# Start-up of the edge-aggregation phase: line length and trailing rows, eight more pre-gathered rows, and the interleaving of degree-weight lookups with the first one-hots

A Trainium2 kernel in Tile, reviewed for correctness before it was run.

## The reference

~~~python
import numpy as np
import jax
import jax.numpy as jnp
def _softmax(x, axis=-1):
    return jax.nn.softmax(x, axis=axis)
def _gelu(x):
    return jax.nn.gelu(x, approximate=True)
def _silu(x):
    return jax.nn.silu(x)
def _sigmoid(x):
    return jax.nn.sigmoid(x)
def _layernorm(x, axis=-1, eps=1e-05):
    m = jnp.mean(x, axis=axis, keepdims=True)
    v = jnp.var(x, axis=axis, keepdims=True)
    return (x - m) / jnp.sqrt(v + eps)
def _scatter_add(tgt, idx, src, axis=0):
    return tgt.at[idx].add(src)
def _segment_sum(src, seg, n):
    return jax.ops.segment_sum(src, seg, n)
kernel_name = 'mk_gnn_resnorm_d1_gnn_r8_d3ed68'
def setup_inputs(seed: int=0):
    np.random.seed(seed)
    _w = jnp.asarray
    def _rec_inputs():
        import jax
        import jax.numpy as jnp
        _gk = jax.random.key(seed)
        x = -0.0002928 + 1 * jax.random.normal(jax.random.fold_in(_gk, 1), (12500, 256), jnp.float32)
        _s = jax.random.randint(jax.random.fold_in(_gk, 2), (100000,), 0, 12500, jnp.int32)
        _d = jax.random.randint(jax.random.fold_in(_gk, 3), (100000,), 0, 12500, jnp.int32)
        _loop = jnp.arange(12500, dtype=jnp.int32)
        src = jnp.concatenate([_s, _d, _loop])
        dst = jnp.concatenate([_d, _s, _loop])
        _o = jnp.argsort(dst, stable=True)
        src = src[_o]
        dst = dst[_o]
        return (x, src, dst)
    x, src, dst = _rec_inputs()
    def _L0_gnn_setup():
        import jax, jax.numpy as jnp
        import numpy as np
        N_NODES = 2048
        N_EDGES = 32768
        D_IN = 256
        D = 256
        H = 512
        E = 64
        TOP_K = 2
        CAP = 1024
        BN_EPS = 1e-05
        def _moe_ff(x, Wg, bg, w1, b1, w2, b2):
            N = x.shape[0]
            logits = x @ Wg + bg
            vals, idx = jax.lax.top_k(logits, TOP_K)
            gates = jax.nn.softmax(vals, axis=-1)
            e_flat = idx.reshape(-1)
            g_flat = gates.reshape(-1)
            tok = jnp.arange(N * TOP_K) // TOP_K
            order = jnp.argsort(e_flat)
            e_s, tok_s, g_s = (e_flat[order], tok[order], g_flat[order])
            counts = jnp.bincount(e_flat, length=E)
            offs = jnp.concatenate([jnp.zeros((1,), counts.dtype), jnp.cumsum(counts)[:-1]])
            rank = jnp.arange(N * TOP_K) - offs[e_s]
            valid = rank < CAP
            slot = jnp.where(valid, e_s * CAP + rank, E * CAP)
            buf = jnp.zeros((E * CAP + 1, D), x.dtype).at[slot].set(x[tok_s])
            h = buf[:E * CAP].reshape(E, CAP, D)
            h1 = jax.nn.gelu(jnp.einsum('ecd,edh->ech', h, w1) + b1[:, None, :], approximate=False)
            h2 = jnp.einsum('ech,ehd->ecd', h1, w2) + b2[:, None, :]
            out_buf = h2.reshape(E * CAP, D)
            y_s = jnp.where(valid[:, None], out_buf[jnp.minimum(slot, E * CAP - 1)], 0.0)
            return jnp.zeros((N, D), x.dtype).at[tok_s].add(g_s[:, None] * y_s)
        def _forward(feats, W_gc, b_gc, W_res, b_res, Wg, bg, w1, b1, w2, b2, gamma, beta, src, dst):
            n = feats.shape[0]
            ones = jnp.ones((src.shape[0],), feats.dtype)
            deg_out = jnp.clip(jax.ops.segment_sum(ones, src, num_segments=n), 1.0)
            deg_in = jnp.clip(jax.ops.segment_sum(ones, dst, num_segments=n), 1.0)
            h = feats * jax.lax.rsqrt(deg_out)[:, None]
            m = jax.ops.segment_sum(h[src], dst, num_segments=n) * jax.lax.rsqrt(deg_in)[:, None]
            gc = m @ W_gc + b_gc
            x = gc + (feats @ W_res + b_res)
            core = _moe_ff(x, Wg, bg, w1, b1, w2, b2)
            y = x + core
            mean = jnp.mean(y, axis=0)
            var = jnp.mean((y - mean) ** 2, axis=0)
            return (y - mean) * jax.lax.rsqrt(var + BN_EPS) * gamma + beta
        key = jax.random.key(seed)
        ks = jax.random.split(key, 16)
        s = lambda d: 1.0 / np.sqrt(d)
        inp = {'feats': jax.random.normal(ks[0], (N_NODES, D_IN), jnp.float32), 'W_gc': jax.random.normal(ks[1], (D_IN, D), jnp.float32) * s(D_IN), 'b_gc': jnp.zeros((D,), jnp.float32), 'W_res': jax.random.normal(ks[2], (D_IN, D), jnp.float32) * s(D_IN), 'b_res': jnp.zeros((D,), jnp.float32), 'Wg': jax.random.normal(ks[3], (D, E), jnp.float32) * s(D), 'bg': jnp.zeros((E,), jnp.float32), 'w1': jax.random.normal(ks[4], (E, D, H), jnp.float32) * s(D), 'b1': jnp.zeros((E, H), jnp.float32), 'w2': jax.random.normal(ks[5], (E, H, D), jnp.float32) * s(H), 'b2': jnp.zeros((E, D), jnp.float32), 'gamma': jnp.ones((D,), jnp.float32), 'beta': jnp.zeros((D,), jnp.float32), 'src': jax.random.randint(ks[6], (N_EDGES,), 0, N_NODES), 'dst': jax.random.randint(ks[7], (N_EDGES,), 0, N_NODES)}
        return inp
    _L0_gnn_all = _L0_gnn_setup()
    _L0_gnn_in = {k: v for k, v in _L0_gnn_all.items() if k in ('W_gc', 'b_gc', 'W_res', 'b_res', 'Wg', 'bg', 'w1', 'b1', 'w2', 'b2', 'gamma', 'beta')}
    del _L0_gnn_all
    return {'x': x, 'src': src, 'dst': dst, 'L0_gnn_W_gc': _L0_gnn_in['W_gc'], 'L0_gnn_b_gc': _L0_gnn_in['b_gc'], 'L0_gnn_W_res': _L0_gnn_in['W_res'], 'L0_gnn_b_res': _L0_gnn_in['b_res'], 'L0_gnn_Wg': _L0_gnn_in['Wg'], 'L0_gnn_bg': _L0_gnn_in['bg'], 'L0_gnn_w1': _L0_gnn_in['w1'], 'L0_gnn_b1': _L0_gnn_in['b1'], 'L0_gnn_w2': _L0_gnn_in['w2'], 'L0_gnn_b2': _L0_gnn_in['b2'], 'L0_gnn_gamma': _L0_gnn_in['gamma'], 'L0_gnn_beta': _L0_gnn_in['beta']}
def reference(x, src, dst, L0_gnn_W_gc, L0_gnn_b_gc, L0_gnn_W_res, L0_gnn_b_res, L0_gnn_Wg, L0_gnn_bg, L0_gnn_w1, L0_gnn_b1, L0_gnn_w2, L0_gnn_b2, L0_gnn_gamma, L0_gnn_beta):
    import jax
    import jax.numpy as jnp
    def _L0_gnn_ref(feats, W_gc, b_gc, W_res, b_res, Wg, bg, w1, b1, w2, b2, gamma, beta, src, dst):
        import jax, jax.numpy as jnp
        import numpy as np
        N_NODES = 2048
        N_EDGES = 32768
        D_IN = 256
        D = 256
        H = 512
        E = 64
        TOP_K = 2
        CAP = 1024
        BN_EPS = 1e-05
        def _moe_ff(x, Wg, bg, w1, b1, w2, b2):
            N = x.shape[0]
            logits = x @ Wg + bg
            vals, idx = jax.lax.top_k(logits, TOP_K)
            gates = jax.nn.softmax(vals, axis=-1)
            e_flat = idx.reshape(-1)
            g_flat = gates.reshape(-1)
            tok = jnp.arange(N * TOP_K) // TOP_K
            order = jnp.argsort(e_flat)
            e_s, tok_s, g_s = (e_flat[order], tok[order], g_flat[order])
            counts = jnp.bincount(e_flat, length=E)
            offs = jnp.concatenate([jnp.zeros((1,), counts.dtype), jnp.cumsum(counts)[:-1]])
            rank = jnp.arange(N * TOP_K) - offs[e_s]
            valid = rank < CAP
            slot = jnp.where(valid, e_s * CAP + rank, E * CAP)
            buf = jnp.zeros((E * CAP + 1, D), x.dtype).at[slot].set(x[tok_s])
            h = buf[:E * CAP].reshape(E, CAP, D)
            h1 = jax.nn.gelu(jnp.einsum('ecd,edh->ech', h, w1) + b1[:, None, :], approximate=False)
            h2 = jnp.einsum('ech,ehd->ecd', h1, w2) + b2[:, None, :]
            out_buf = h2.reshape(E * CAP, D)
            y_s = jnp.where(valid[:, None], out_buf[jnp.minimum(slot, E * CAP - 1)], 0.0)
            return jnp.zeros((N, D), x.dtype).at[tok_s].add(g_s[:, None] * y_s)
        def _forward(feats, W_gc, b_gc, W_res, b_res, Wg, bg, w1, b1, w2, b2, gamma, beta, src, dst):
            n = feats.shape[0]
            ones = jnp.ones((src.shape[0],), feats.dtype)
            deg_out = jnp.clip(jax.ops.segment_sum(ones, src, num_segments=n), 1.0)
            deg_in = jnp.clip(jax.ops.segment_sum(ones, dst, num_segments=n), 1.0)
            h = feats * jax.lax.rsqrt(deg_out)[:, None]
            m = jax.ops.segment_sum(h[src], dst, num_segments=n) * jax.lax.rsqrt(deg_in)[:, None]
            gc = m @ W_gc + b_gc
            x = gc + (feats @ W_res + b_res)
            core = _moe_ff(x, Wg, bg, w1, b1, w2, b2)
            y = x + core
            mean = jnp.mean(y, axis=0)
            var = jnp.mean((y - mean) ** 2, axis=0)
            return (y - mean) * jax.lax.rsqrt(var + BN_EPS) * gamma + beta
        return _forward(feats, W_gc, b_gc, W_res, b_res, Wg, bg, w1, b1, w2, b2, gamma, beta, src, dst)
    x = _layernorm(x + _L0_gnn_ref(x, L0_gnn_W_gc, L0_gnn_b_gc, L0_gnn_W_res, L0_gnn_b_res, L0_gnn_Wg, L0_gnn_bg, L0_gnn_w1, L0_gnn_b1, L0_gnn_w2, L0_gnn_b2, L0_gnn_gamma, L0_gnn_beta, src, dst), axis=-1)
    return x
_drawn_inputs = setup_inputs
def setup_inputs(seed=0):
    import zlib
    import numpy as np
    out = dict(_drawn_inputs(seed))
    spreads = {'L0_gnn_b_gc': (0.0, 0.1),
     'L0_gnn_b_res': (0.0, 0.1),
     'L0_gnn_bg': (0.0, 0.1),
     'L0_gnn_b1': (0.0, 0.1),
     'L0_gnn_b2': (0.0, 0.1),
     'L0_gnn_gamma': (1.0, 0.2),
     'L0_gnn_beta': (0.0, 0.1)}
    factors = {}
    for name, (base, spread) in spreads.items():
        noise = np.random.default_rng([zlib.crc32(name.encode()), seed]).standard_normal(out[name].shape)
        drawn = base * np.exp(spread * noise) if base else spread * noise
        out[name] = jnp.asarray(drawn.astype(out[name].dtype))
    for name, factor in factors.items():
        out[name] = (out[name] * factor).astype(out[name].dtype)
    return out
~~~

## The kernel before

This version passed the check below.

Parts that the change does not touch are left out, as marked.

~~~python
import heapq
from contextlib import ExitStack
import concourse.bass as bass
import concourse.tile as tile
from concourse import mybir
from concourse._compat import with_exitstack
F32 = mybir.dt.float32
F16 = mybir.dt.float16
BF16 = mybir.dt.bfloat16
I32 = mybir.dt.int32
U32 = mybir.dt.uint32
AF = mybir.ActivationFunctionType
ALU = mybir.AluOpType
AX = mybir.AxisListType
PSUM = bass.MemoryType.PSUM
DRAM = bass.MemoryType.DRAM
P = 128
N = 12500
D = 256
H = 512
E = 64
CAP = 1024
EPS = 1e-5
M = 212500
NT = (N + P - 1) // P
NP = NT * P
RAG = N - (NT - 1) * P
EP = 125
EC = M // EP
G = 25
GA = 8
GD = G - GA
KG = EC // G
CK = 4
SW = 78
SEG = -(-EC // SW)
RK = 8
GR = 12
HG = 34
HC = HG * GR
HE = HC * P
L = 1622
NL = -(-(M - HE) // L)
UG = HG + NL
MC = UG * GR
SKIP = L - GR * P
BITS = SKIP.bit_length()
LAST = M - HE - (NL - 1) * L
assert LAST <= GR * P
PA = 40
CA = PA * GR
PW = 14 * P
NPW = 2 * NP // PW
W = P
SL = 64
NE = 104
ES = 40
ET = 56
NOWHERE = 2 * NP
BEHIND = (1 << 14) - 1
MARK = 256
SHIFT = 23
H_STEP = (GR * P * N << 8) // M
L_STEP = (L * N << 8) // M
L_FROM = HE * N // M
D1 = D + 1
def center(g):
    if g < HG:
        return (H_STEP * g) >> 8
    return L_FROM + ((L_STEP * (g - HG)) >> 8)
def first_node(g):
    return min(max(center(g) - SL, 0), N - W)
def last_node(g):
    return min(center(g) + SL, N - W)
TU = 16
TA = 48
NA = TA * P
ZR = NP - NA
TOKENS_A = [
# ... lines 80 to 83 left out
TOKENS_B = [
# ... lines 85 to 88 left out
MOST_A = 14 * TU
WIDE = 3
RPE = CAP // P
NSLOT = E * RPE
WROW = 2 * H + 4 * D + 4
OUTSIDE = 1000000.0
GROUPS = [(t, 7) for t in range(0, 91, 7)] + [(91, 6)]
UNITS = TA // 4
D2 = D + 2
LOADS = [(t, 8) for t in range(0, 96, 8)] + [(96, 1), (97, 1)]
NODES_B = [(t, 4) for t in range(TA, 96, 4)] + [(96, 1), (97, 1)]
DL = D + E
# ... lines 101 to 138 left out
):
    nc = tc.nc
    V, S, T, GP = nc.vector, nc.scalar, nc.tensor, nc.gpsimd
    DVE, SP = mybir.EngineType.DVE, mybir.EngineType.SP
    EVERY = {
        mybir.EngineType.PE, DVE, mybir.EngineType.Activation, mybir.EngineType.Pool, SP,
    }
    dram = ctx.enter_context(tc.tile_pool(name="dram", bufs=1, space=DRAM))
    const = ctx.enter_context(tc.tile_pool(name="const", bufs=1))
    h_d = dram.tile([N, D], F32, name="h_d")
    xa_d = dram.tile([NA, D2], F32, name="xa_d")
    xb_d = dram.tile([N - NA, D2], F32, name="xb_d")
    oa_d = dram.tile([sum(TOKENS_A) * TU, D], F32, name="oa_d")
    og_d = dram.tile([E * CAP + P, D], F32, name="og_d")
    acc_d = dram.tile([1 + NPW, P, PW], F32, name="acc_d")
    z_d = dram.tile([2 * ZR + E * CAP, D], F32, name="z_d")
# ... lines 155 to 162 left out
    r_in = const.tile([P, NT], F32)
    d_in = const.tile([P, NT], F32)
    root = const.tile([P, NT], F32)
    d_out = const.tile([P, NT], F32)
    route = ctx.enter_context(tc.tile_pool(name="route", bufs=1))
    total = route.tile([P, E], F32)
    tables = route.tile([P, 2, 2, NSLOT], I32)
    snd = route.tile([P, NSLOT], BF16)
    total_a = route.tile([P, E], F32)
    slot_a = route.tile([P, NSLOT], I32)
    pos_a = route.tile([P, 2, TA], I32)
    ix_a = route.tile([P, 2, TA], F32)
    rk_a = route.tile([P, 2, TA], F32)
    from_a = route.tile([E, E], F32)
    exp_a = route.tile([1, 2, E], I32)
    over_a = route.tile([1, 1], F32)
    room = route.tile([1, 2, E], F32)
    stat = route.tile([P, 2, 25, 6], F32)
    slot, sorted_ = tables[:, 0], tables[:, 1]
    flat = tables.rearrange("p a b c -> p (a b c)")
    accp = ctx.enter_context(tc.tile_pool(name="acc", bufs=1))
    acc = accp.tile([P, 2 * NP], F32)
# ... lines 185 to 187 left out
    edge = edge_stack.enter_context(tc.tile_pool(name="edge", bufs=1))
    wcat = edge.tile([P, 4, DL], F32)
    bias = edge.tile([P, DL], F32)
    src_col = edge.tile([P, MC], I32)
    rel = edge.tile([P, MC], F32)
    mark = edge.tile([P, NL * GR], BF16)
    n0_row = edge.tile([1, UG], I32)
    n0_b = edge.tile([P, UG], F32)
    bad = edge.tile([P, 10], F32)
    fits = edge.tile([P, 2], F32)
    n0_lane = edge.tile([P, 1], F32)
    unfit_i = edge.tile([1, 1], I32)
    bad_n = edge.tile([1, 1], I32)
    def by_group(v):
        return v.rearrange("p (g r) -> p g r", r=GR)
    def hot(o, v2, n, g, lane_b):
# ... lines 204 to 212 left out
    def rsqrt(pool, o, d, tag=""):
        shape = [d.shape[0], d.shape[1]]
        r = pool.tile(shape, F32, name="rsq_r" + tag)
        S.activation(r, d, AF.Sqrt)
        V.reciprocal(r, r)
        q = pool.tile(shape, F32, name="rsq_q" + tag)
# ... lines 219 to 223 left out
    ps2 = sums.enter_context(tc.tile_pool(name="s_ps2", bufs=2, space=PSUM))
    ps1 = sums.enter_context(tc.tile_pool(name="s_ps1", bufs=1, space=PSUM))
    inner = sums.enter_context(ExitStack())
    one = inner.enter_context(tc.tile_pool(name="s_one", bufs=1))
    hp = inner.enter_context(tc.tile_pool(name="s_hot", bufs=5))
    sp2 = inner.enter_context(tc.tile_pool(name="s_out", bufs=2))
    tab = ps1.tile([P, NSLOT], F32, name="tab")
    banks = [ps1.tile([P, 4 * P], F32, name=f"bank{i}") for i in range(2)]
    p_banks = [ps1.tile([P, 4 * P], F32, name=f"p{i}") for i in range(2)]
    yp_a = ps1.tile([P, 2, D], F32, name="yp_a")
    hp_a = [b[:, D1 : D1 + MOST_A] for b in p_banks]
    RR, RINGS, OR = 4, 5, 4
    ring_all = one.tile([P, RINGS * RR * D1], F32, name="ring")
# ... lines 237 to 241 left out
    line = line_stack.enter_context(tc.tile_pool(name="line", bufs=1))
    HALF = (L + 2) // 2
    raw = line.tile([P, 2 * L + 2 * HALF], F32, name="lines")
# ... lines 245 to 250 left out
    n_left = line.tile([P, 1], F32, name="n_left")
# ... lines 252 to 296 left out
    lane_b = const.tile([P, P], BF16)
# ... lines 298 to 301 left out
    diff = const.tile([P, P], I32)
    GP.iota(diff, pattern=[[1, P]], base=0, channel_multiplier=-1)
    place = const.tile([P, SW], F32)
# ... lines 305 to 308 left out
    part_i = const.tile([P, 1], I32)
    GP.iota(part_i, pattern=[[1, 1]], base=0, channel_multiplier=1)
    slots = const.tile([P, NSLOT], F16)
# ... lines 312 to 329 left out
    ident = const.tile([P, P], F32)
# ... lines 331 to 333 left out
    ones_f = const.tile([P, P], F32)
    V.memset(ones_f, 1.0)
    lane = const.tile([P, P], F32)
    V.tensor_copy(lane, lane_b)
    before = const.tile([P, P], BF16)
    V.tensor_scalar(before, diff, 0.0, None, op0=ALU.is_gt)
    below = const.tile([P, E], F32)
    V.tensor_scalar(below, diff[:, :E], 0.0, None, op0=ALU.is_lt)
    ones_b = const.tile([P, P], BF16)
    V.memset(ones_b, 1.0)
    part = const.tile([P, 1], F32)
    V.tensor_copy(part, part_i)
    back = const.tile([P, 1], F32)
    V.tensor_scalar_mul(back, part, -1.0)
    steps = const.tile([P, P], F32)
    V.tensor_scalar(steps, diff, 1.0, -0.5, op0=ALU.is_equal, op1=ALU.mult)
    V.scalar_tensor_tensor(steps, ident, 0.5, steps, op0=ALU.mult, op1=ALU.add)
    wrap = const.tile([P, P], F32)
# ... lines 352 to 354 left out
    zero = hp.tile([P, OR, W], F32, name="o")
    GP.memset(zero, 0.0)
    zero = zero.rearrange("p a b -> p (a b)")
    for a in range(0, PW, OR * W):
        n = min(OR * W, PW - a)
        nc.sync.dma_start(acc_d[0][:, a : a + n], zero[:, :n])
    def x_in(t0, n):
        r = rows(t0)
        nc.sync.dma_start(xs[:r, t0 : t0 + n], part_of(x, t0, n))
    first = [(0, 7), (ET - 7, 7)] + [(t, 7) for t in range(7, ET - 7, 7)]
    second = [(t, n) for t, n in GROUPS if t >= ET] + [(NT - 1, 1)]
    for t0, n in first:
        x_in(t0, n)
    root_at = const.tile([P, 1], F32)
    V.memset(root_at, 1.0)
    S.activation(root_at, root_at, AF.Sqrt)
    full, last_n = HC // P, HC % P
    for k, to in enumerate((src_col, rel)):
        S.copy(f_cols[:, k, :full], g_cols[:, k, :full])
        S.copy(f_cols[:last_n, k, full], g_cols[:last_n, k, full])
        q = ps2.tile([P, 4 * P], F32, name="q")
        for i, (a, n) in enumerate(blocks):
            T.transpose(q[:, a : a + n], f_cols[:n, k, i], ident[:n, :n])
        S.copy(to[:, :HC], q[:, :HC])
    def wait_at(c):
        return xs[:, ET + c]
    for c in range(ES):
        GP.indirect_dma_start(
            out=wait_at(c),
            out_offset=None,
            in_=x,
            in_offset=bass.IndirectOffsetOnAxis(ap=src_col[:, c : c + 1], axis=0),
        )
    NS = SEG * RK
    place = rel[:EP, MC - (SEG * SW) // 2 :].bitcast(BF16)
    GP.iota(
        place.rearrange("p (s c) -> p s c", c=SW), pattern=[[0, SEG], [1, SW]], base=1,
        channel_multiplier=0, allow_small_or_imprecise_dtypes=True,
    )
    place = place[:, :EC]
    top8 = scrap_of(NS)[:EP].bitcast(F32)
    top_i = scrap_of(NS)[:EP]
    some_i = scrap_of(NS)[:EP]
    pos = scrap_of(SEG * (RK + 1))[:EP].rearrange("p (s k) -> p s k", k=RK + 1)
    lo2, hi2, len2 = (
        raw[:EP, 2 * EC + EC // 2 + k * NS : 2 * EC + EC // 2 + (k + 1) * NS]
        .bitcast(BF16)
        .rearrange("p (s b) -> p s b", b=2)
        for k in range(3)
    )
    key = raw[:EP, EC : 2 * EC]
    ends = raw[:EP, 2 * EC : 2 * EC + EC // 2].bitcast(BF16)
    by_seg = ends[:, : (SEG - 1) * SW].rearrange("p (s c) -> p s c", c=SW)
    V.memset(pos[:, :, RK:], 0)
    V.memset(bad, 0.0)
    V.scalar_tensor_tensor(key, dst_t, float(P), place, op0=ALU.mult, op1=ALU.add)
    V.tensor_tensor(ends[:, : EC - 1], dst_t[:, : EC - 1], dst_t[:, 1:], op=ALU.is_lt)
    V.memset(by_seg[:, :, SW - 1 :], 1.0)
    V.memset(ends[:, EC - 1 :], 1.0)
    V.tensor_tensor(key, key, ends, op=ALU.mult)
    for s in range(SEG):
        V.max(top8[:, s * RK : (s + 1) * RK], key[:, s * SW : min((s + 1) * SW, EC)])
    src_lo = scrap_of(P)
    V.tensor_single_scalar(src_lo, g_cols[:, 0, 0], P - 1, op=ALU.bitwise_and)
    lo_b = scrap_of(P // 2).bitcast(BF16)
    V.tensor_copy(lo_b, src_lo)
    OH = 6
    of_lo = [
        raw[:, EC + i * 2 * P : EC + (i + 1) * 2 * P].bitcast(BF16) for i in range(OH)
    ]
    spread_p = [yp_a.rearrange("p a b -> p (a b)"), tab]
    def compare_lo(v):
        b, o = spread_p[v % 2], of_lo[v % OH]
        for j in range(4):
            c = 4 * v + j
            T.matmul(
                b[:, j * P : (j + 1) * P], ident_b[:, c : c + 1].to_broadcast([P, P]), lo_b,
                start=True, stop=True,
            )
        S.activation(o, b, AF.Square, bias=back)
        S.activation(o, o, AF.Relu, bias=ones_f[:, 0:1], scale=-1.0)
    for v in range(OH):
        compare_lo(v)
    V.tensor_copy(top_i, top8)
    V.tensor_scalar(
        some_i, top_i, 7, P - 1, op0=ALU.arith_shift_right, op1=ALU.bitwise_and
    )
    V.tensor_copy(lo2, some_i[:, :, None].to_broadcast([EP, NS, 2]))
    V.tensor_single_scalar(some_i, top_i, 14, op=ALU.arith_shift_right)
    V.tensor_copy(hi2, some_i[:, :, None].to_broadcast([EP, NS, 2]))
    V.tensor_single_scalar(
        pos[:, :, :RK], top_i.rearrange("p (s k) -> p s k", k=RK), P - 1, op=ALU.bitwise_and
    )
    V.tensor_tensor(
        len2.rearrange("p (s k) b -> p s k b", k=RK),
        pos[:, :, :RK, None].to_broadcast([EP, SEG, RK, 2]),
        pos[:, :, 1:, None].to_broadcast([EP, SEG, RK, 2]),
        op=ALU.subtract,
    )
    deg0 = banks[0][:, :NT]
    wide = SEG * (P + NT) // 2
    for j in range(RK):
        v = ring_all[:EP, j % 2 * wide : (j % 2 + 1) * wide].bitcast(BF16)
        o_lo = v[:, : SEG * P].rearrange("p (k c) -> p k c", c=P)
        o_hi = v[:, SEG * P :].rearrange("p (k c) -> p k c", c=NT)
        of_j = slice(j * SEG, (j + 1) * SEG)
        hot(o_hi, hi2[:, of_j], NT, SEG, lane_b)
        by_two = o_hi.rearrange("p k (a b) -> p k a b", b=2)
        V.tensor_tensor(
            by_two, by_two,
            len2[:, of_j, None, :].to_broadcast([EP, SEG, NT // 2, 2]), op=ALU.mult,
        )
        hot(o_lo, lo2[:, of_j], P, SEG, lane_b)
        for i in range(SEG):
            T.matmul(
                deg0, o_lo[:, i], o_hi[:, i],
                start=j + i == 0, stop=j == RK - 1 and i == SEG - 1,
            )
    V.tensor_single_scalar(cen, cen, 8, op=ALU.arith_shift_right)
    V.tensor_scalar(lim[:, 0], cen, float(-SL), 0.0, op0=ALU.add, op1=ALU.max)
    V.tensor_scalar_min(lim[:, 0], lim[:, 0], float(N - W))
    V.tensor_scalar(lim[:, 1], cen, float(SL), float(N - W), op0=ALU.add, op1=ALU.min)
    V.tensor_tensor(lim[:, 0], begin, lim[:, 0], op=ALU.max)
    V.tensor_tensor(lim[:, 0], lim[:, 0], lim[:, 1], op=ALU.min)
    V.tensor_copy(n0_row, lim[:, 0])
    n0_p = ps2.tile([P, 4 * P], F32, name="q")
    T.matmul(n0_p[:, :UG], ones_f[0:1], lim[:, 0], start=True, stop=True)
    src_hi = scrap_f(NE).bitcast(I32)
    hi = scrap_f(NE)
    V.tensor_single_scalar(src_hi, src_col[:, :NE], 7, op=ALU.arith_shift_right)
    V.tensor_copy(hi, src_hi)
    V.tensor_scalar_max(d_in, deg0, 1.0)
    def weight(o, d, a, b):
        S.activation(a, d, AF.Sqrt)
        V.reciprocal(a, a)
        V.tensor_mul(b, a, a)
        V.tensor_mul(b, b, d)
        V.tensor_scalar(b, b, -0.5, 1.5, op0=ALU.mult, op1=ALU.add)
        V.tensor_mul(o, a, b)
    rest = scrap_f(NT)
    weight(r_in, d_in, rest, scrap_f(NT))
    r_of = scrap_f(3 * NT // 2).bitcast(BF16).rearrange("p (m t) -> p m t", m=3)
    V.tensor_copy(r_of[:, 0], r_in)
    V.tensor_sub(rest, r_in, r_of[:, 0])
    V.tensor_copy(r_of[:, 1], rest)
    V.tensor_sub(r_of[:, 2], rest, r_of[:, 1])
    V.tensor_copy(n0_b, n0_p[:, :UG])
    V.tensor_sub(
        by_group(rel[:, :HC]), by_group(rel[:, :HC]),
        n0_b[:, :HG, None].to_broadcast([P, HG, GR]),
    )
    fac = scrap_f(NE)
    hit = scrap_f(NT)
    looked = [b[:, : 4 * NT].rearrange("p (j t) -> p j t", t=NT) for b in banks]
    def look(v):
        for j in range(4):
            for m in range(3):
                T.matmul(
                    looked[(v + 1) % 2][:, j], of_lo[v % OH][:, j * P : (j + 1) * P],
                    r_of[:, m], start=m == 0, stop=m == 2,
                )
    def found(v):
        for j in range(4):
            c = 4 * v + j
# ... lines 519 to 522 left out
    def scaled(t0, n, by_act):
        r = rows(t0)
        xt = xs[:r, t0 : t0 + n]
        if by_act:
            for t in range(n):
                S.activation(xt[:, t], xt[:, t], AF.Copy, scale=r_in[:r, t0 + t : t0 + t + 1])
        else:
            V.tensor_mul(xt, xt, r_in[:r, t0 : t0 + n, None].to_broadcast([r, n, D]))
    def h_out(t0, n):
        r = rows(t0)
        nc.sync.dma_start(part_of(h_d, t0, n), xs[:r, t0 : t0 + n])
    def check_order():
        junk = flat.bitcast(BF16)[:EP, : EC - 1]
        V.tensor_tensor(junk, dst_t[:, 1:], dst_t[:, : EC - 1], op=ALU.is_lt)
        V.tensor_scalar(
            junk, junk, 0.5, None, op0=ALU.is_gt, op1=ALU.add, accum_out=bad[:EP, 6:7]
        )
    def check_runs():
        runs = top8[:, :SEG]
        V.tensor_reduce(runs[:, : SEG - 1], by_seg, axis=AX.X, op=ALU.add)
        V.tensor_reduce(
            runs[:, SEG - 1 :], ends[:, (SEG - 1) * SW :], axis=AX.X, op=ALU.add
        )
        V.tensor_scalar(
# ... lines 547 to 688 left out
    def squeeze(bit, a, n, q):
        by = 1 << bit
        lo = max(a, by)
        w = l_w[:, a : a + n]
        return [
# ... lines 694 to 701 left out
            ),
        ]
    LAG, LAG_B = 11, 7
    AHEAD = 12
    todo, given_at = [], []
    def lag_at(t):
        return min(LAG if t < CA else LAG_B, max(1, (MC - 10 - t) // 12))
    def at_row(c, f):
        heapq.heappush(todo, (c, len(given_at), f))
        given_at.append(c)
    def later(t, f, k=1):
        at_row(t + k * lag_at(t), f)
    queue = {"gp": [], "pp": []}
# ... lines 715 to 722 left out
    def sync(i, on):
        tc.add_manual_dep(
# ... lines 725 to 727 left out
        )
    laid_to = [HC]
    turning, to_turn = [0], []
    def hold(t, f):
        to_turn.append(f)
        next_turn(t)
    def next_turn(t):
        while to_turn and turning[0] < 2:
            turning[0] += 1
            to_turn.pop(0)(t)
    def free_turn(t):
        turning[0] -= 1
        next_turn(t)
    spare = flat.bitcast(F32)
    o_of, o_last, row_last = {}, {}, {}
    p_of, s_of = {}, {}
    def one_hot(c):
        assert c < laid_to[0]
        u, j = divmod(c, OR)
        if j == 0:
            o_of[u] = hp.tile([P, OR, W], F32, name="o")
        if c < NE:
            o_last[u] = V.tensor_scalar(
                o_of[u][:, j], lane, rel[:, c : c + 1], fac[:, c : c + 1],
                op0=ALU.is_equal, op1=ALU.mult,
            )
        else:
            o_last[u] = V.tensor_scalar(
                o_of[u][:, j], lane, rel[:, c : c + 1], None, op0=ALU.is_equal
            )
    def row(c):
        g, j = divmod(c, GR)
        u, k = divmod(c, RR)
        if c < ES:
            h_row = wait_at(c)
        else:
            r = ring[u % RINGS]
            h_row = r[:, k]
            i = GP.indirect_dma_start(
                out=r[:, k, :D],
                out_offset=None,
                in_=x if c < NE else h_d,
                in_offset=bass.IndirectOffsetOnAxis(ap=src_col[:, c : c + 1], axis=0),
            )
            if k == 0 and u - RINGS in row_last:
                sync(i, row_last.pop(u - RINGS))
        n = D
        if g >= HG:
            n = D1
            if k == 0:
                S.copy(r[:, :, D], mark[:, c - HC : c - HC + RR])
        if j == 0:
            p_of[g] = p_banks[g % 2][:, :D1]
            own(g)
        v, m = divmod(c, OR)
        i = T.matmul(
            p_of[g][:, :n], o_of[v][:, m], h_row[:, :n], start=j == 0, stop=j == GR - 1
        )
        if m == 0:
            sync(i, o_last.pop(v))
        if m == OR - 1:
            del o_of[v]
        if k == RR - 1 and c >= ES:
            row_last[u] = i
        if j == GR - 1:
            later(c, lambda t: out_of(g, n, t), 0.5)
    own_of, own_begins = {}, {}
    def own(g):
        if g < HG:
            return
        if (g - HG) % 4 == 0:
            n = min(4, UG - g)
            own_begins["from"] = g
            _, own_begins["n0"] = nc.values_load_multi_w_load_instructions(
# ... lines 802 to 809 left out
    def out_of(g, n, t):
        if g % 2 == 0:
            s_of["s"] = sp2.tile([P, 2, D1], F32, name="s")
        s = s_of["s"][:, g % 2]
        S.copy(s[:, :n], p_of.pop(g)[:, :n])
        later(t, lambda t: add_own(g, s, t))
    def add_own(g, s, t):
        if g < HG:
            hold(t, lambda t: turn(g, s, t))
            return
# ... lines 820 to 823 left out
    def turn(g, s, t):
        q = ps2.tile([P, 4 * P], F32, name="q")
# ... lines 826 to 830 left out
    BETWEEN = 12
# ... lines 832 to 867 left out
    def fetch(t0):
# ... lines 869 to 871 left out
        xts[t0] = two.tile([P, 2, D], F32, name="xt", bufs=3)
        S.dma_start(xts[t0][:r, :n], x[t0 * P : t0 * P + (n - 1) * P + r].rearrange(
            "(t p) d -> p t d", p=r))
    def nodes(t0, n, t):
# ... lines 876 to 879 left out
        def of(name, shape, dt=F32, bufs=None):
            v[name] = two.tile(shape, dt, name=name, bufs=bufs or 3)
# ... lines 882 to 888 left out
        def turn_x(t):
            v["q"] = ps2.tile([P, 4 * P], F32, name="q")
# ... lines 891 to 1014 left out
        def entries(i, k, t):
            at = two.tile([P, NSLOT], BF16, name="at", bufs=4)
# ... lines 1017 to 1020 left out
            vals = two.tile([P, 2, P], BF16, name="vals", bufs=4)
# ... lines 1022 to 1029 left out
        def enter(i, k, at, vals, t):
            for m in range(2):
                T.matmul(
                    tab, vals[:r, m], at[:r],
                    start=t0 + i in (0, TA) and k + m == 0,
                    stop=t0 + i in (TA - 1, NT - 1) and k + m == 2,
                )
            if t0 + i == TA - 1 and k == 1:
                at_row(t + 2, pass_a)
        scale(t)
# ... lines 1040 to 1054 left out
    xT_a = strip(2 * 2 * P, 2)
    h1_a = strip(4 * MOST_A, 2)
    (found_a,), (base_a,), (ix_at,) = strip(8 * E), strip(E), strip(8)
    ix_at = ix_at.rearrange("p (k t) -> p k t", k=2)
    sorted_a = flat[:, 3 * D : 3 * D + NSLOT]
    parts_a = pairs_of(TOKENS_A, MOST_A)
    END_A = MC + 20
    def order_of(one, total, room, ord_p, exp, over):
        junk, cnt, pos, perm = one([E, E]), one([E, 1]), one([E, 2]), one([E, E])
        V.scalar_tensor_tensor(
            junk, total[:E], 1.0, ident[:E, :E], op0=ALU.mult, op1=ALU.mult, accum_out=cnt
        )
        V.tensor_scalar(
# ... lines 1068 to 1077 left out
        for k in range(2):
            T.matmul(ord_p[:, k], pos[:, k : k + 1], perm, start=True, stop=True)
        V.tensor_copy(exp[:, 0], ord_p[:, 0])
        V.tensor_scalar_mul(exp[:, 1], ord_p[:, 0], float(RPE))
# ... lines 1082 to 1085 left out
    def shut(t):
        return hp_a[(t // GR + 1) % 2]
    def pass_a(t):
        second, node = (xT_a[0], xT_a[1])
        V.tensor_single_scalar(second, tab, P * (NT + 1) - 0.5, op=ALU.is_gt)
        V.scalar_tensor_tensor(node, second, float(-NP), tab, op0=ALU.mult, op1=ALU.add)
        V.tensor_scalar(slot_a, node, float(-P), 0.0, op0=ALU.add, op1=ALU.max)
        spot = 0
        def one(shape):
# ... lines 1095 to 1185 left out
        def turn_rows(q, t):
            z = ps2.tile([P, 4 * P], F32, name="q")
# ... lines 1188 to 1307 left out
    def lay(j, which, t):
        v = l_out[which]
        q = ps2.tile([P, 4 * P], F32, name="q").rearrange("p (a b) -> p a b", b=P)
# ... lines 1311 to 1369 left out
    def tally(k, a, n):
        for j in range(a, a + n):
# ... lines 1372 to 1375 left out
            else:
                T.matmul(
                    deg_s, s_los[k % 2][:, j - GD], o_his[k % 2][:, j],
                    start=k == 0 and j == GD, stop=k == KG - 1 and j == G - 1,
                )
    s_sb = late[:, spot : spot + NT]
    def counted():
        V.tensor_copy(s_sb, deg_s)
    def counted_b():
        T.matmul(deg, steps, s_sb, start=False, stop=True)
    def counted_c():
        V.tensor_scalar_max(d_out, deg, 1.0)
# ... lines 1388 to 1394 left out
    def counted_d():
        T.matmul(bad_p, ones_f[:, 0:1], bad[:, 8:9], start=True, stop=True)
    def counted_e():
        V.tensor_scalar_add(bad_n, bad_p, float(LAST - L))
        V.tensor_scalar(unfit_i, bad_p, float(LAST - L), 0.0, op0=ALU.add, op1=ALU.is_gt)
    def spread(ops, a, b):
        for i, f in enumerate(ops):
            at_row(a + (b - a) * i // len(ops), lambda t, f=f: f())
    def lanes():
        by_row = scrap_of(P // 2).bitcast(BF16)
        V.tensor_copy(by_row, part.to_broadcast([P, P]))
        T.transpose(lane_p, by_row, ident_b)
    BY_DVE = 2
    for i, (t0, n) in enumerate(first):
        for k in range(n - BY_DVE):
            at_row(5 * i + k, lambda t, a=t0 + k: scaled(a, 1, True))
        at_row(5 * i + 2, lambda t, a=t0 + n - BY_DVE: scaled(a, BY_DVE, False))
        at_row(5 * i + 5, lambda t, t0=t0, n=n: h_out(t0, n))
    for i, (t0, n) in enumerate(second):
        at_row(min(t0 + n - ET, ES) + 1, lambda t, t0=t0, n=n: x_in(t0, n))
        a = 28 + 9 * i
        for k in range(n):
            at_row(a + k, lambda t, a=t0 + k: scaled(a, 1, True))
        at_row(a + n, lambda t, t0=t0, n=n: h_out(t0, n))
    for u in range(4, NE // 4):
        at_row(4 * u - 16, lambda t, u=u: look(u))
        at_row(4 * u - 14, lambda t, u=u: found(u))
    for u in range(OH + 3, NE // 4):
        at_row(4 * u - 35, lambda t, u=u: compare_lo(u))
    for i in (0, NPW // 2):
        at_row(22, lambda t, i=i: zero_piece(i))
    for i, f in enumerate((check_order, check_runs, check_windows)):
        at_row(60 + 10 * i, lambda t, f=f: f())
    at_row(92, lambda t: lines_in())
    at_row(98, lambda t: src_in())
    for i in (1, NPW // 2 + 1, 2, NPW // 2 + 2):
        at_row(104, lambda t, i=i: zero_piece(i))
    at_row(106, lambda t: weights_in())
    at_row(NE, lambda t: lanes())
    COUNT_FROM, COUNT_TO = 112, CA - 54
    for k in range(KG):
# ... lines 1436 to 1443 left out
    for i, f in enumerate((counted, counted_b, counted_c, counted_d, counted_e)):
        at_row(COUNT_TO + 12 + 3 * i, lambda t, f=f: f())
    lays = [(j, which) for j in range(0, GR, 4) for which in range(2)]
    lay_from = HC - AHEAD - (3 * len(lays) + 4 + 4 + NL * GR // P + 6)
    spread(marking(), 108, 158)
    spread(squeezing(), 160, lay_from - 2)
# ... lines 1450 to 1452 left out
        at_row(400 + 8 * i, lambda t, i=i: weigh(i))
        at_row(404 + 8 * i, lambda t, i=i: weigh_b(i))
    for i, f in enumerate((weigh_c, weigh_d, weigh_e)):
        at_row(434 + 4 * i, lambda t, f=f: f())
    def go(c0, c1):
        for c in range(c0, c0 + AHEAD):
            one_hot(c)
        for c in range(c0, c1):
            row(c)
            if c + AHEAD < c1:
                one_hot(c + AHEAD)
            while todo and todo[0][0] <= c:
                heapq.heappop(todo)[2](c)
        while todo:
            t, _, f = heapq.heappop(todo)
            f(t)
    for v in range(4):
        look(v)
        found(v)
        if v < 3:
            compare_lo(OH + v)
    go(0, CA)
    phase.__exit__(None, None, None)
    line_stack.close()
    unfit = nc.values_load(bad_n[0:1, 0:1])
    with tc.If(unfit > 0), ExitStack() as stack:
        two = stack.enter_context(tc.tile_pool(name="g_two", bufs=2))
        a, b, r_o = (two.tile([P, NT], F32, name=n, bufs=1) for n in ("w_a", "w_b", "w_o"))
        weight(r_o, d_out, a, b)
        with tc.For_i(0, NT - 1, 1) as t:
            v = two.tile([P, D], F32, name="r_c")
# ... lines 1484 to 1486 left out
        v = two.tile([P, D], F32, name="r_c")
# ... lines 1488 to 1492 left out
        def everywhere(e, n):
            s_c = two.tile([P, 1], I32, name="s_c")
            d_i = two.tile([P, 1], I32, name="d_i")
# ... lines 1496 to 1498 left out
            for t, v in ((s_c, src), (d_i, dst)):
                v = v[bass.ds(e, P)] if n == P else v[e : e + n]
                nc.sync.dma_start(t[:n], v.rearrange("(p c) -> p c", c=1))
            d_c = two.tile([P, 1], F32, name="d_c")
            V.tensor_copy(d_c, d_i)
            r_c = two.tile([P, D], F32, name="r_c")
            GP.indirect_dma_start(
                out=r_c,
                out_offset=None,
# ... lines 1508 to 1510 left out
            with tc.For_i(0, NT, 1) as t:
                o_c = two.tile([P, P], F32, name="o_c")
                V.tensor_scalar(o_c, lane, d_c, None, op0=ALU.is_equal)
                V.tensor_scalar_add(d_c, d_c, float(-P))
                p_c = ps2.tile([P, 4 * P], F32, name="q").rearrange("p (a b) -> p a b", b=P)
                for h in range(2):
                    T.matmul(
                        p_c[:, h], r_c[:, h * P : (h + 1) * P], o_c, start=True, stop=True
                    )
                T.matmul(p_c[:, 2, 0:1], o_c, ones_f[:, 0:1], start=True, stop=True)
                m = acc2[:, :, bass.ds(t * P, P)]
                V.tensor_add(m, p_c[:, 0:2], m)
# ... lines 1523 to 1529 left out
        V.tensor_mul(root, d_in, r_in)
        V.memset(rel, -1.0)
        nc.sync.dma_start(
            acc_d[1:].rearrange("a p f -> p a f"), acc.rearrange("p (a f) -> p a f", f=PW)
        )
    nodes_stack = sums.enter_context(ExitStack())
    two = nodes_stack.enter_context(tc.tile_pool(name="s_two", bufs=2))
# ... lines 1537 to 1550 left out
    with tc.manual_schedule(engines=EVERY):
        fetch(0)
        for i in range(4):
            at_row(CA + 4 + 20 * i, lambda t, i=i: cleared([3 + i, NPW - 4 + i]))
        nodes_go[0] = True
        begin_nodes(CA)
        go(CA, MC)
    nodes_stack.close()
    inner.close()
    one = sums.enter_context(tc.tile_pool(name="s_end", bufs=1))
    rank = one.tile([P, NSLOT], F32)
    GP.iota(
        rank, pattern=[[0, E], [P, RPE]], base=0, channel_multiplier=1,
        allow_small_or_imprecise_dtypes=True,
    )
    to = one.tile([P, NSLOT], F32)
    GP.iota(
        to, pattern=[[CAP, E], [P, RPE]], base=2 * ZR, channel_multiplier=1,
        allow_small_or_imprecise_dtypes=True,
    )
    held = one.tile([P, NSLOT], F32)
    V.tensor_tensor(
        held.rearrange("p (e b) -> p e b", b=RPE), rank.rearrange("p (e b) -> p e b", b=RPE),
        total_a[:, :, None].to_broadcast([P, E, RPE]), op=ALU.add,
    )
    V.scalar_tensor_tensor(held, held, CAP - 0.5, tab, op0=ALU.is_lt, op1=ALU.mult)
    second = one.tile([P, NSLOT], F32)
    V.tensor_single_scalar(second, held, P * (NT + 1) - 0.5, op=ALU.is_gt)
    node = one.tile([P, NSLOT], F32)
    V.scalar_tensor_tensor(node, second, float(-NP), held, op0=ALU.mult, op1=ALU.add)
    V.tensor_scalar(slot[:, 0], node, float(-P - NA), 0.0, op0=ALU.add, op1=ALU.max)
    V.tensor_copy(snd, second)
    V.scalar_tensor_tensor(to, held, 0.0, to, op0=ALU.is_equal, op1=ALU.mult)
    V.scalar_tensor_tensor(to, second, float(ZR), to, op0=ALU.mult, op1=ALU.add)
    V.tensor_tensor(slot[:, 1], to, slot[:, 0], op=ALU.add)
    exp_b = route.tile([1, 2, E], I32)
    over_b = one.tile([1, 1], F32)
    over_n = route.tile([1, 1], I32)
    names = iter(range(9))
    order_of(
        lambda shape: one.tile(shape, F32, name=f"ord{next(names)}"), total, room[:, 1],
# ... lines 1592 to 1596 left out
    with ExitStack() as stack:
        wp = stack.enter_context(tc.tile_pool(name="w", bufs=3))
        one = stack.enter_context(tc.tile_pool(name="x_one", bufs=1))
        two = stack.enter_context(tc.tile_pool(name="x_two", bufs=2))
        ps1 = stack.enter_context(tc.tile_pool(name="x_ps1", bufs=1, space=PSUM))
        ps2 = stack.enter_context(tc.tile_pool(name="x_ps2", bufs=2, space=PSUM))
        REGS = 4
        def load(e):
            w = wp.tile([P, WROW], F32, name="w")
            nc.sync.dma_start(w, wpack[bass.ds(e, 1)].rearrange("a p f -> p (a f)"))
            bb = wp.tile([P, D], F32, name="bb")
            nc.sync.dma_start(bb, b2[bass.ds(e, 1)].to_broadcast([P, D]))
            return w, bb
        def gather(at, n, of=xb_d):
            xg = []
            for k in range(n):
                g = two.tile([P, D2], F32, name="xg", bufs=13)
# ... lines 1614 to 1621 left out
        def turn(xg):
            n = len(xg)
            xtp = ps1.tile([P, 2, 4 * P], F32, name="xtp")
# ... lines 1625 to 1629 left out
            xT = two.tile([P, 2, WIDE * P], F32, name="xT")
            V.tensor_copy(xT[:, :, : n * P], xtp[:, :, : n * P])
            return xT
        def hidden(w, xT, m):
            w1 = w[:, : 2 * H].rearrange("p (c h) -> p c h", h=H)
            h1 = two.tile([P, 4, WIDE * P], F32, name="h1")
            for j in range(4):
                hp = ps2.tile([P, 4 * P], F32, name="hp", bufs=3)
# ... lines 1638 to 1647 left out
        def gates_of(xg, second):
            gate = two.tile([P, 4], F32, name="gate", bufs=4)
# ... lines 1650 to 1655 left out
        def products(w, bb, h1, m):
            w2 = w[:, 2 * H : 2 * H + 4 * D].rearrange("p (c d) -> p c d", d=D)
            for k in range(-(-m // P)):
                r = min(P, m - k * P)
                yp = ps2.tile([P, D], F32, name="yp")
# ... lines 1661 to 1665 left out
                yo = two.tile([P, D], F32, name="yo", bufs=6)
# ... lines 1667 to 1679 left out
        def brought(u):
            y = two.tile([P, 4, D2], F32, name="cy")
# ... lines 1682 to 1685 left out
        def added(y, at, i, of=oa_d):
            for k in range(2):
                o = two.tile([P, D], F32, name="co", bufs=6)
# ... lines 1689 to 1698 left out
        def turned_nodes(y, u):
            for h in range(2):
                q = ps1.tile([P, 4 * P], F32, name="cq")
# ... lines 1702 to 1706 left out
        AHEAD = 3
# ... lines 1708 to 1741 left out
        snd_sorted = one.tile([P, NSLOT], F32)
# ... lines 1743 to 1760 left out
        with tc.If(nc.values_load(over_n[0:1, 0:1]) > 0):
            with tc.For_i(0, E, 1) as e:
                w, bb = load(e)
                at = two.tile([P, RPE], I32, name="at")
# ... lines 1765 to 1769 left out
            none = two.tile([P, D], F32, name="yo", bufs=6)
            V.memset(none, 0.0)
            nc.sync.dma_start(og_d[E * CAP :], none)
            late_a = one.tile([P, 2, TA], F32)
# ... lines 1774 to 1779 left out
            with tc.For_i(0, UNITS, 1) as u:
                y = brought(u)
                at = two.tile([P, 2, 4], I32, name="at3")
# ... lines 1783 to 1788 left out
            with tc.For_i(0, E, 1) as e:
                w, bb = load(e)
                at = two.tile([P, 2, RPE], I32, name="at2")
                V.tensor_copy(at, slot[:, :, bass.ds(e * RPE, RPE)])
                second = two.tile([P, RPE], F32, name="second")
# ... lines 1794 to 1798 left out
    with ExitStack() as stack:
        one = stack.enter_context(tc.tile_pool(name="f_one", bufs=1))
        two = stack.enter_context(tc.tile_pool(name="f_two", bufs=2))
        xq = stack.enter_context(tc.tile_pool(name="f_x", bufs=6))
        zq_stack = stack.enter_context(ExitStack())
        zq = zq_stack.enter_context(tc.tile_pool(name="f_z", bufs=4))
        ps1 = stack.enter_context(tc.tile_pool(name="f_ps1", bufs=1, space=PSUM))
        ps2 = stack.enter_context(tc.tile_pool(name="f_ps2", bufs=5, space=PSUM))
        gam = one.tile([P, 2], F32)
        nc.sync.dma_start(gam, gamma.rearrange("(h p) -> p h", p=P))
        bet = one.tile([P, 2], F32)
        nc.sync.dma_start(bet, beta.rearrange("(h p) -> p h", p=P))
        z4 = z_d[: 2 * ZR].rearrange("(k t p) d -> p k t d", p=P, k=2)
        root_of = one.tile([P, 1], F32)
        S.activation(root_of, ones_f[:, 0:1], AF.Sqrt)
        for t0, n in NODES_B:
            r = rows(t0)
            zt = zq.tile([P, 2, 4, D], F32, name="zt")
# ... lines 1817 to 1825 left out
            for h in range(2):
                q = ps2.tile([P, 4, P], F32, name="q")
# ... lines 1828 to 1848 left out
        def fetch(k):
            if k < len(order):
                t0, n = order[k]
                xt[k] = xq.tile([P, 8, D], F32, name="z")
# ... lines 1853 to 1855 left out
        mv = one.tile([P, 2, 2, 2], F32)
# ... lines 1857 to 1860 left out
        mean = one.tile([P, 2], F32)
        var = one.tile([P, 2], F32)
        gap = one.tile([P, 2], F32)
# ... lines 1864 to 1869 left out
        amp = one.tile([P, 2], F32)
        rsqrt(one, amp, var, "_f")
        V.tensor_mul(amp, amp, gam)
        base = one.tile([P, 2], F32)
        V.tensor_mul(base, mean, amp)
        V.tensor_sub(base, bet, base)
        d_amp = one.tile([P, 2, P], F32)
        d_base = one.tile([P, 2, P], F32)
# ... lines 1878 to 1880 left out
        for g, units in enumerate(sets):
            st = two.tile([P, 16, 6], F32, name="st")
# ... lines 1883 to 1885 left out
            for u in units:
# ... lines 1887 to 1895 left out
                for i in range(0, n, 2):
                    k = min(2, n - i)
                    q = ps2.tile([P, 4, P], F32, name="q")
# ... lines 1899 to 1913 left out
            m = two.tile([P, 16], F32, name="m")
            V.tensor_add(m[:, :n], st[:, :n, 1], st[:, :n, 4])
            V.tensor_scalar_mul(m[:, :n], m[:, :n], -0.5)
            gap = two.tile([P, 16], F32, name="gap")
            V.tensor_sub(gap[:, :n], st[:, :n, 1], st[:, :n, 4])
            V.tensor_mul(gap[:, :n], gap[:, :n], gap[:, :n])
            ve = two.tile([P, 16], F32, name="ve")
# ... lines 1921 to 1925 left out
            rs = two.tile([P, 16], F32, name="rs")
# ... lines 1927 to 1943 left out
def kernel(**inputs):
# ... lines 1945 to 1968 left out
    for name, v in given.items():
        v = np.ascontiguousarray(v)
        arrays[f"in_{name}"] = v
        args[name] = nc.dram_tensor(
            f"in_{name}", v.shape, mybir.dt.from_np(v.dtype), kind="ExternalInput"
        ).ap()
    args["out"] = nc.dram_tensor("out_0", (N, D), F32, kind="ExternalOutput").ap()
# ... lines 1976 to 1980 left out
~~~

## The change

The change shortens the edge-aggregation phase at both ends. A line length of 1624 leaves the last line with 1124 edges, so only `ROWS` = 1593 rows are run instead of 1596. At the start, eight more source rows are gathered early into the still idle `flat` table. The `look`/`found` weight lookups, which used to run as a block before the first row, are spread between the first one-hots and rows so that TensorE can start sooner.

~~~diff
--- before.py
+++ after.py
@@ -38,24 +38,26 @@
 GR = 12
 HG = 34
 HC = HG * GR
 HE = HC * P
-L = 1622
+L = 1624
 NL = -(-(M - HE) // L)
 UG = HG + NL
 MC = UG * GR
 SKIP = L - GR * P
 BITS = SKIP.bit_length()
 LAST = M - HE - (NL - 1) * L
 assert LAST <= GR * P
+ROWS = MC - (GR - -(-LAST // P))
 PA = 40
 CA = PA * GR
 PW = 14 * P
 NPW = 2 * NP // PW
 W = P
 SL = 64
 NE = 104
-ES = 40
+EA = 40
+ES = 48
 ET = 56
 NOWHERE = 2 * NP
 BEHIND = (1 << 14) - 1
 MARK = 256
@@ -375,24 +377,28 @@
         q = ps2.tile([P, 4 * P], F32, name="q")
         for i, (a, n) in enumerate(blocks):
             T.transpose(q[:, a : a + n], f_cols[:n, k, i], ident[:n, :n])
         S.copy(to[:, :HC], q[:, :HC])
-    def wait_at(c):
-        return xs[:, ET + c]
-    for c in range(ES):
-        GP.indirect_dma_start(
-            out=wait_at(c),
-            out_offset=None,
-            in_=x,
-            in_offset=bass.IndirectOffsetOnAxis(ap=src_col[:, c : c + 1], axis=0),
-        )
-    NS = SEG * RK
     place = rel[:EP, MC - (SEG * SW) // 2 :].bitcast(BF16)
     GP.iota(
         place.rearrange("p (s c) -> p s c", c=SW), pattern=[[0, SEG], [1, SW]], base=1,
         channel_multiplier=0, allow_small_or_imprecise_dtypes=True,
     )
     place = place[:, :EC]
+    def wait_at(c):
+        if c < EA:
+            return xs[:, ET + c]
+        return flat.bitcast(F32)[:, (c - EA) * D : (c - EA + 1) * D]
+    def first_row(c):
+        GP.indirect_dma_start(
+            out=wait_at(c),
+            out_offset=None,
+            in_=x,
+            in_offset=bass.IndirectOffsetOnAxis(ap=src_col[:, c : c + 1], axis=0),
+        )
+    for c in range(EA):
+        first_row(c)
+    NS = SEG * RK
     top8 = scrap_of(NS)[:EP].bitcast(F32)
     top_i = scrap_of(NS)[:EP]
     some_i = scrap_of(NS)[:EP]
     pos = scrap_of(SEG * (RK + 1))[:EP].rearrange("p (s k) -> p s k", k=RK + 1)
@@ -434,8 +440,10 @@
         S.activation(o, b, AF.Square, bias=back)
         S.activation(o, o, AF.Relu, bias=ones_f[:, 0:1], scale=-1.0)
     for v in range(OH):
         compare_lo(v)
+    for c in range(EA, ES):
+        first_row(c)
     V.tensor_copy(top_i, top8)
     V.tensor_scalar(
         some_i, top_i, 7, P - 1, op0=ALU.arith_shift_right, op1=ALU.bitwise_and
     )
@@ -482,8 +490,13 @@
     src_hi = scrap_f(NE).bitcast(I32)
     hi = scrap_f(NE)
     V.tensor_single_scalar(src_hi, src_col[:, :NE], 7, op=ALU.arith_shift_right)
     V.tensor_copy(hi, src_hi)
+    V.tensor_copy(n0_b, n0_p[:, :UG])
+    V.tensor_sub(
+        by_group(rel[:, :HC]), by_group(rel[:, :HC]),
+        n0_b[:, :HG, None].to_broadcast([P, HG, GR]),
+    )
     V.tensor_scalar_max(d_in, deg0, 1.0)
     def weight(o, d, a, b):
         S.activation(a, d, AF.Sqrt)
         V.reciprocal(a, a)
@@ -497,13 +510,8 @@
     V.tensor_copy(r_of[:, 0], r_in)
     V.tensor_sub(rest, r_in, r_of[:, 0])
     V.tensor_copy(r_of[:, 1], rest)
     V.tensor_sub(r_of[:, 2], rest, r_of[:, 1])
-    V.tensor_copy(n0_b, n0_p[:, :UG])
-    V.tensor_sub(
-        by_group(rel[:, :HC]), by_group(rel[:, :HC]),
-        n0_b[:, :HG, None].to_broadcast([P, HG, GR]),
-    )
     fac = scrap_f(NE)
     hit = scrap_f(NT)
     looked = [b[:, : 4 * NT].rearrange("p (j t) -> p j t", t=NT) for b in banks]
     def look(v):
@@ -704,9 +712,9 @@
     LAG, LAG_B = 11, 7
     AHEAD = 12
     todo, given_at = [], []
     def lag_at(t):
-        return min(LAG if t < CA else LAG_B, max(1, (MC - 10 - t) // 12))
+        return min(LAG if t < CA else LAG_B, max(1, (ROWS - 10 - t) // 12))
     def at_row(c, f):
         heapq.heappush(todo, (c, len(given_at), f))
         given_at.append(c)
     def later(t, f, k=1):
@@ -756,8 +764,9 @@
                 o_of[u][:, j], lane, rel[:, c : c + 1], None, op0=ALU.is_equal
             )
     def row(c):
         g, j = divmod(c, GR)
+        last = j == GR - 1 or c == ROWS - 1
         u, k = divmod(c, RR)
         if c < ES:
             h_row = wait_at(c)
         else:
@@ -780,17 +789,17 @@
             p_of[g] = p_banks[g % 2][:, :D1]
             own(g)
         v, m = divmod(c, OR)
         i = T.matmul(
-            p_of[g][:, :n], o_of[v][:, m], h_row[:, :n], start=j == 0, stop=j == GR - 1
+            p_of[g][:, :n], o_of[v][:, m], h_row[:, :n], start=j == 0, stop=last
         )
         if m == 0:
             sync(i, o_last.pop(v))
         if m == OR - 1:
             del o_of[v]
         if k == RR - 1 and c >= ES:
             row_last[u] = i
-        if j == GR - 1:
+        if last:
             later(c, lambda t: out_of(g, n, t), 0.5)
     own_of, own_begins = {}, {}
     def own(g):
         if g < HG:
@@ -1057,9 +1066,9 @@
     (found_a,), (base_a,), (ix_at,) = strip(8 * E), strip(E), strip(8)
     ix_at = ix_at.rearrange("p (k t) -> p k t", k=2)
     sorted_a = flat[:, 3 * D : 3 * D + NSLOT]
     parts_a = pairs_of(TOKENS_A, MOST_A)
-    END_A = MC + 20
+    END_A = ROWS + 20
     def order_of(one, total, room, ord_p, exp, over):
         junk, cnt, pos, perm = one([E, E]), one([E, 1]), one([E, 2]), one([E, E])
         V.scalar_tensor_tensor(
             junk, total[:E], 1.0, ident[:E, :E], op0=ALU.mult, op1=ALU.mult, accum_out=cnt
@@ -1415,13 +1424,14 @@
         a = 28 + 9 * i
         for k in range(n):
             at_row(a + k, lambda t, a=t0 + k: scaled(a, 1, True))
         at_row(a + n, lambda t, t0=t0, n=n: h_out(t0, n))
-    for u in range(4, NE // 4):
-        at_row(4 * u - 16, lambda t, u=u: look(u))
+    for u in range(3, NE // 4):
+        if u > 3:
+            at_row(4 * u - 16, lambda t, u=u: look(u))
         at_row(4 * u - 14, lambda t, u=u: found(u))
-    for u in range(OH + 3, NE // 4):
-        at_row(4 * u - 35, lambda t, u=u: compare_lo(u))
+    for u in range(OH, NE // 4):
+        at_row(max(0, 4 * u - 35), lambda t, u=u: compare_lo(u))
     for i in (0, NPW // 2):
         at_row(22, lambda t, i=i: zero_piece(i))
     for i, f in enumerate((check_order, check_runs, check_windows)):
         at_row(60 + 10 * i, lambda t, f=f: f())
@@ -1455,8 +1465,11 @@
     for i, f in enumerate((weigh_c, weigh_d, weigh_e)):
         at_row(434 + 4 * i, lambda t, f=f: f())
     def go(c0, c1):
         for c in range(c0, c0 + AHEAD):
+            if c < NE and c % 4 == 0:
+                look(c // 4 + 1)
+                found(c // 4)
             one_hot(c)
         for c in range(c0, c1):
             row(c)
             if c + AHEAD < c1:
@@ -1465,13 +1478,9 @@
                 heapq.heappop(todo)[2](c)
         while todo:
             t, _, f = heapq.heappop(todo)
             f(t)
-    for v in range(4):
-        look(v)
-        found(v)
-        if v < 3:
-            compare_lo(OH + v)
+    look(0)
     go(0, CA)
     phase.__exit__(None, None, None)
     line_stack.close()
     unfit = nc.values_load(bad_n[0:1, 0:1])
@@ -1553,9 +1562,9 @@
         for i in range(4):
             at_row(CA + 4 + 20 * i, lambda t, i=i: cleared([3 + i, NPW - 4 + i]))
         nodes_go[0] = True
         begin_nodes(CA)
-        go(CA, MC)
+        go(CA, ROWS)
     nodes_stack.close()
     inner.close()
     one = sums.enter_context(tc.tile_pool(name="s_end", bufs=1))
     rank = one.tile([P, NSLOT], F32)
~~~

## The check

The check is the build for the chip, then a run in the instruction-level simulator with its race detector on. The run must end, and the outputs must be finite and agree with the reference within bounds. The ways it can end:

A. it passes
B. a data race: two accesses to the same memory (SBUF, PSUM or DRAM) that nothing orders, a PSUM bank conflict among them
C. a semaphore race: a wait that different increments can meet, or an increment or clear that is not ordered with a wait and can change what the wait sees
D. deadlock or hang: instructions wait on each other for ever, whether the build finds the cycle, the simulator stops, or the run times out
E. NaN or inf turns up in an output or on the way
F. wrong values: finite, but they differ from the reference by more than the check allows
G. a read of memory that was never written or still holds another tile's data, or an access out of bounds
H. the build refuses the kernel: no space, an operand or instruction that the hardware rules do not allow, or a check of the builder such as low-precision accumulation
I. the chip stops the program with an error

## The review, before the run

**Least trusted: when `found(3)` is issued relative to `one_hot(12)`.**

For `c < NE`, `one_hot(c)` reads `fac[:, c : c + 1]`. `fac` is `scrap_f(NE)`, with no memset in the shown code. `found(v)` covers columns 4v..4v+3 and appears to be the only writer of `fac` (its body is partly hidden).

The old code ran `look(v); found(v)` for v = 0..3 before `go(0, CA)`, so columns 0..15 were ready. Later units run `found(u)` at row 4u-14, and `one_hot(4u)` is issued at row 4u-12, which leaves two rows of slack.

New trace of `go(0, CA)` with `AHEAD` = 12:
- Prologue c=0: `look(1)`, `found(0)`, then one-hots 0..3.
- Prologue c=4: `look(2)`, `found(1)`, then one-hots 4..7.
- Prologue c=8: `look(3)`, `found(2)`, then one-hots 8..11.
- Main loop c=0: `row(0)`, then `one_hot(c + AHEAD)` = `one_hot(12)`, and only then `while todo and todo[0][0] <= c`.

`found(3)` is queued by `at_row(4 * u - 14, ...)` with u=3, which is row -2. No row -2 exists, and nothing pops `todo` before row 0. It is therefore issued after `one_hot(12)`.

Both are VectorE work on one tile. The recorded order is read, then write, so dependency tracking preserves the wrong order instead of repairing it, and no race results. One-hots 13..15 follow at rows 1..3 and are correct. Only column 12 is read too early.

That column is scratch at that moment. If it was never written on some partition, it holds NaN in the simulator. `is_equal` followed by `mult` with NaN gives NaN in every column of that partition's one-hot. The matmul of row 12, the first of group 1, contracts over partitions, so its whole 128-node window becomes NaN. The feature norm over nodes then spreads NaN to all outputs.

If the scratch reuses fully written bytes, the factor is finite garbage for 128 edges, giving wrong values instead. The allocator is hidden. `place` shows such reuse covering only `:EP` = 125 partitions, which would leave three partitions unwritten.

**Other places, found safe**
- `flat` as gather target: 4·`NSLOT` = 2048 words = 8·256, an exact fit. Rows 40..47 read it before `check_order` overwrites it at row 60. Tile orders gather, matmul and overwrite, as it already did for `xs`.
- Hidden early users of `flat`: the gathers come after the visible `g_cols` read and after `compare_lo`, so an earlier reader gets a WAR dependency.
- `looked` banks: `look(1)` writes `banks[0]`, and `deg0` there was already read by `V.tensor_scalar_max(d_in, deg0, 1.0)`. `look(v+1)` and `found(v)` use opposite banks.
- `of_lo` ring of six: `compare_lo(6..8)` at row 0 reuse entries 0..2, already read by `look(0..2)`. `compare_lo(9)` at row 1 follows `look(3)`. `look(6)` at row 8 follows `compare_lo(6)`.
- Second `go(CA, ROWS)`: c ≥ 480, so the `c < NE` guard skips the lookups.
- Row truncation: NL = 99, UG = 133, MC = 1596, LAST = 160276 − 98·1624 = 1124, i.e. nine rows, so ROWS = 1593. Last row 1592 is g=132, j=8; `stop=last` closes the group and `out_of` is queued. `o_last[398]` exists with one one-hot, and the mark slice ends at 1188 = NL·GR.
- Truncation assumes squeezing moves edges toward position 0. `lo = max(a, by)` is compatible with that.
- `L`: SKIP = 88, BITS still 7. `raw` grows by six words and HALF = 813 keeps 4-byte alignment. A line with too few droppable edges takes the existing fallback.
- Moving the `rel` subtraction earlier keeps it after `n0_p` and before any one-hot.
- Moving the `place` iota ahead of the gathers touches `rel[:, 738:]`, disjoint from `rel[:, :HC]`.

Chances: A 6%, B 3%, C 1%, D 2%, E 47%, F 16%, G 22%, H 2%, I 1%.

Forecast: E.

## The result

The version read memory that it had not written, or went out of bounds.

~~~text
RuntimeError: Attempt to read data for sbuf tensor rel_97 (id: 27) accessed memory that's partially uninitialized
~~~

## The repair

A later version passed the same check. Against the failing version:

~~~diff
--- before.py
+++ after.py
@@ -1419,21 +1419,20 @@
             at_row(5 * i + k, lambda t, a=t0 + k: scaled(a, 1, True))
         at_row(5 * i + 2, lambda t, a=t0 + n - BY_DVE: scaled(a, BY_DVE, False))
         at_row(5 * i + 5, lambda t, t0=t0, n=n: h_out(t0, n))
     for i, (t0, n) in enumerate(second):
         at_row(min(t0 + n - ET, ES) + 1, lambda t, t0=t0, n=n: x_in(t0, n))
         a = 28 + 9 * i
         for k in range(n):
             at_row(a + k, lambda t, a=t0 + k: scaled(a, 1, True))
         at_row(a + n, lambda t, t0=t0, n=n: h_out(t0, n))
-    for u in range(3, NE // 4):
-        if u > 3:
-            at_row(4 * u - 16, lambda t, u=u: look(u))
+    for u in range(4, NE // 4):
+        at_row(4 * u - 16, lambda t, u=u: look(u))
         at_row(4 * u - 14, lambda t, u=u: found(u))
     for u in range(OH, NE // 4):
         at_row(max(0, 4 * u - 35), lambda t, u=u: compare_lo(u))
     for i in (0, NPW // 2):
         at_row(22, lambda t, i=i: zero_piece(i))
     for i, f in enumerate((check_order, check_runs, check_windows)):
         at_row(60 + 10 * i, lambda t, f=f: f())
     at_row(92, lambda t: lines_in())
     at_row(98, lambda t: src_in())
@@ -1464,18 +1463,20 @@
         at_row(404 + 8 * i, lambda t, i=i: weigh_b(i))
     for i, f in enumerate((weigh_c, weigh_d, weigh_e)):
         at_row(434 + 4 * i, lambda t, f=f: f())
     def go(c0, c1):
         for c in range(c0, c0 + AHEAD):
             if c < NE and c % 4 == 0:
                 look(c // 4 + 1)
                 found(c // 4)
             one_hot(c)
+        if c0 < NE:
+            found(c0 // 4 + AHEAD // 4)
         for c in range(c0, c1):
             row(c)
             if c + AHEAD < c1:
                 one_hot(c + AHEAD)
             while todo and todo[0][0] <= c:
                 heapq.heappop(todo)[2](c)
         while todo:
             t, _, f = heapq.heappop(todo)
             f(t)
~~~

## Which parts matter

Each of these was run through the same check:

- only the part of the repair at lines 1428 to 1430 (from `for u in range(3, NE // 4):`) of the failing version: read memory that it had not written, or went out of bounds, as before
- only the part of the repair at lines 1473 to 1473 (from `for c in range(c0, c1):`) of the failing version: passed the check

## Why

**Cause.** `found(3)`, which by its call pattern fills `fac` columns 12 to 15, is issued after `one_hot(12)` has read column 12. Three lines combine:

- In `go`, the loop over `range(c0, c0 + AHEAD)` calls `found(c // 4)` only at c = 0, 4 and 8. That covers units 0, 1 and 2, hence columns 0 to 11.
- Unit 3 is left to `at_row(4 * u - 14, lambda t, u=u: found(u))`, now starting at u = 3. Its row is 4·3 − 14 = −2.
- In the main loop, the trip for row c issues `row(c)`, then `one_hot(c + AHEAD)`, and only then pops `todo`. At c = 0 this gives `row(0)`, `one_hot(12)`, and then the entry for row −2.

For `c < NE`, `one_hot` passes `fac[:, c : c + 1]` as its second scalar. The one-hot of column 12 therefore reads a factor that no `found` has written. The body of `found` is not fully printed, but by its call pattern its write and this read touch the same bytes, with the read first in code order. Dependency tracking can only keep that order, so there is no race.

For later units the scheme is sound. `found(u)` goes out at the end of row 4u − 14, and `one_hot(4u)` is issued in row 4u − 12. Only u = 3 asks for a row that does not exist. The earlier version ran `look` and `found` for v = 0 to 3 before `go(0, CA)`.

**The message.** The tool names `rel_97`, although the operand in the code is `fac`. `one_hot` also reads `rel[:, c : c + 1]`, but `S.copy(to[:, :HC], q[:, :HC])` filled those columns on all partitions. The reading that fits is that `scrap_f` carves `fac` out of the part of `rel` not yet in use, as `place` is carved from `rel[:EP, MC - (SEG * SW) // 2 :]`. The body of `scrap_f` is not printed, so this is inferred.

"Partially" would fit a column that `place` had written on 125 partitions only, leaving three unwritten. The evidence does not settle that.

**The repair.** These lines remove the fault:

`if c0 < NE:`
`found(c0 // 4 + AHEAD // 4)`

With c0 = 0 they call `found(3)` after the first twelve one-hots and before the row loop. `look(3)` has already been issued at c = 8. With c0 = `CA` = 480 the guard skips them. Run alone, this part passed. It is a cure, because the real factors are now written before `one_hot(12)` reads them.

The other part starts the queue loop at u = 4 again and drops the `if u > 3:`. Run alone, it still read unwritten memory. It removes the late `found(3)` and supplies no earlier one. In the complete repair it only drops a second `found(3)`. That duplicate was harmless in the run that kept it: it pops at row 0, before `look(5)`, which is queued for row 4 and is the next to overwrite the bank that `look(3)` wrote.

Since the `go` lines alone pass, the rest of the change needed no repair for this check: `ROWS`, the new `L`, the eight rows in `flat`, and the moved `rel` subtraction.

## On a chip

Yes, it would do harm: by the code, row 12's 128 one-hots would be scaled by whatever bytes lay in that column, so group 1's sums would be wrong, and the normalisation over nodes would carry the error into all outputs. This rests on the code alone; no chip run is shown.

## The review in hindsight

The review found the cause exactly: `found(3)` at row −2, popped only after `one_hot(12)`, with no race because the wrong order is kept. The runs of parts confirm it.

It chose E instead of G, giving G 22%. The step that went wrong comes after "If it was never written on some partition, it holds NaN in the simulator": the trace of that NaN through the matmul to the outputs. It assumed that the simulator would execute the read and let the NaN travel. The tool refused the read itself, before any later instruction could spread a value. The question was how the version fails first, and in the branch of the review's own trace that led to NaN, the first bad event was a read of a column never written on some partition, which is G in plain words.

Its remark that scratch reuse like `place` covers only 125 partitions fits "partially uninitialized" in a message naming `rel`. Before the run that remark spoke for unwritten bytes against F; it did not by itself decide between E and G.

## What to carry to other kernels

When start-up work moves from a block before a loop into a queue keyed by loop position, compute the key of the first entries. A key below the first trip fires only at the first pop, so compare that pop with the first consumer in code order.

Count which units the prologue covers and which the queue covers, and check the unit on the seam separately. When the earliest bad event is a VectorE read of unwritten SBUF, expect the check to stop there instead of at the NaN that might follow.
